# A change to a kernel

A Trainium2 kernel in raw Bass. Each change is traced through the code before it is run; then its result is given, and at the end why.

## The inputs

The reference program's inputs, by name, type and shape:

~~~text
x: float32 [8, 256, 320]
ctx_768: float32 [8, 77, 192]
L0_xattn_Wq: float32 [320, 320]
L0_xattn_Wk: float32 [192, 320]
L0_xattn_Wv: float32 [192, 320]
L0_xattn_Wq_ca: float32 [4, 320]
L0_xattn_Wk_ca: float32 [192, 320]
L0_xattn_Wv_ca: float32 [192, 320]
L0_xattn_Wout: float32 [320, 320]
L0_xattn_b_out: float32 [320]
L1_xattn_Wq: float32 [320, 320]
L1_xattn_Wk: float32 [192, 320]
L1_xattn_Wv: float32 [192, 320]
L1_xattn_Wo: float32 [320, 320]
L1_xattn_bo: float32 [320]
~~~

## The kernel

This version passes the check below. Parts that the changes do not touch are left out, as marked.

~~~python
import concourse.bass as bass
from concourse import mybir
from contextlib import ExitStack
import numpy as np
B, SQ, H = 8, 256, 320
CTX, CAD, T = 77, 192, 4
QT = SQ // 128
CK = CAD // 2
HEADS0, D0, KEYS0 = 8, 40, CTX - T
HEADS1, D1, KEYS1 = 20, 16, CTX
HG0 = [3, 3, 2]
G0 = [h * D0 for h in HG0]
CCOL = HEADS0 * CAD
NC = CCOL // 128
PAIRS = HEADS0 // 2
HT = HEADS0 * T
SCALE0, SCALE1 = float(D0) ** -0.5, float(D1) ** -0.5
CA_ROW = 96
STACK = 9
WQ0C, WOC, WQ1C = H + CA_ROW - G0[2] + HT, 384, 384
KB, XK = 220, HEADS0 * (D0 + 1) + 24
HEADS_OF_TILE = [[0, 2, 4], [1, 3, 5], [6, 7]]
STRIPS1 = [(t, s) for t in range(3) for s in range(4)]
SLOTS, LAST = B + 2, B - 1
KT0 = 3 * WQ0C
def offsets(sizes):
    return [sum(sizes[:i]) for i in range(len(sizes))]
GO0, HO0 = offsets(G0), offsets(HG0)
SMALL = {"ident": 128, "head0": 3, "head8k": 24, "head8v": 24, "head96": HEADS0, "par": 2, "bias1": 3}
def job_order():
    out = []
    def jobs(batch, name, *idx):
        out.extend((name, i, batch) for i in (idx or (0,)))
# ... lines 34 to 113 left out
JOB = job_order()
# ... lines 115 to 142 left out
def xattn_kernel(nc, t):
    f32, f32r, bf16 = mybir.dt.float32, mybir.dt.float32r, mybir.dt.bfloat16
    ALU, ACT, AX = mybir.AluOpType, mybir.ActivationFunctionType, mybir.AxisListType.X
    es = ExitStack()
    with es:
        def sb(name, shape, dt=f32):
            return es.enter_context(nc.sbuf_tensor(name, shape, dt))
        def sem(name):
            return es.enter_context(nc.semaphore(name))
        def flat(buf):
            return buf if len(buf.shape) == 2 else buf[:, :, :].rearrange("p a n -> p (a n)")
        small = sb("small", [128, sum(SMALL.values())])
# ... lines 155 to 191 left out
        u0, u1, uc = sb("u0", [128, 4, SQ]), sb("u1", [128, 5, SQ]), sb("uc", [128, PAIRS, CAD])
        rb0, rb1, rbc = sb("rb0", [128, 3, SQ]), sb("rb1", [128, 3, SQ]), sb("rbc", [128, PAIRS, CAD])
        den0, rec0 = sb("den0", [128, 16]), sb("rec0", [128, 16])
        den1, rec1 = sb("den1", [128, 40]), sb("rec1", [128, 40])
# ... lines 196 to 201 left out
        def inside(buf, at=0, n=H):
            return buf[0:CK, at:at + 2 * n].rearrange("p (j n) -> p j n", j=2)
        kp1flat = flat(kp1)
        enc = flat(u1)[0:CK, 0:2 * B * CTX].rearrange("p (j b k) -> p j b k", j=2, b=B)
        wk0, wv0, wk1 = inside(v1, 3 * PAIRS * 128), inside(flat(atu1)), inside(flat(q1), 0, WQ1C)
        ca_whole = kp1flat[0:3 * HT, 0:B * CAD]
        wkca, wvca = (inside(kp1flat, B * CAD + 2 * H * i) for i in range(2))
        wv1 = inside(flat(rb1))
        wq0t = v1[0:120, 0:3 * PAIRS * 128].rearrange("p (g n) -> p g n", g=3)
        wq0w = prob[:, 0:3 * WQ0C].rearrange("p (g n) -> p g n", g=3)
        wo0w, wq1w, wo1w = (flat(x1all)[:, a:a + n].rearrange("p (g n) -> p g n", g=3)
                            for a, n in ((0, 3 * WOC), (3 * WOC, 3 * WQ1C), (0, 3 * H)))
        kt0lo = prob[0:120, KT0:KT0 + 3 * B * KEYS0].rearrange("p (b g k) -> p b g k", g=3, b=B)
        sel_whole = flat(uc)[:, 0:6 * KEYS1]
        k2bd, v2bd = u0, atu0
        v2whi = flat(at1hi).rearrange("p (a n) -> p a n", a=2)
        v2wlo = flat(at0lo).rearrange("p (a n) -> p a n", a=2)
        spare = flat(xkeys)
        vz, onez = spare[0:KEYS1, 0:HEADS1 * 32], spare[0:KEYS1, HEADS1 * 32:HEADS1 * 32 + 64]
        whole, rden = u0[:, 0:3, :], flat(uc).rearrange("p (k q) -> p k q", q=SQ)
        lasthi, lastlo = at0hi, at0lo
        bank = [es.enter_context(nc.psum_tensor(f"bank{i}", [128, 512], f32)) for i in range(8)]
        def dram(name, shape):
            return nc.dram_tensor(name, shape, f32, kind="Internal").ap()
# ... lines 226 to 229 left out
        r0_d, r1_d, rc_d = dram("rec0_scratch", (2, 4 * SQ)), dram("rec1_scratch", (4, 5 * SQ)), dram("recc_scratch", (2, PAIRS * CAD))
        full = [sem(f"bank{i}_full") for i in range(8)]
        free = [sem(f"bank{i}_drained") for i in range(8)]
        enc_in, wk0_in, wv0_in, wkca_in, wk1_in, wv1_in, wq0t_in = (
            sem(n) for n in ("enc_loaded", "wk0_loaded", "wv0_loaded", "wkca_loaded", "wk1_loaded", "wv1_loaded", "wq0t_loaded"))
        wq0_in, wq1_in, wo0_in, wo1_in = (sem(n) for n in ("wq0_loaded", "wq1_loaded", "wo0_loaded", "wo1_loaded"))
        ca_in, small_in, sel_in, expand_in = (sem(n) for n in ("ca_loaded", "small_loaded", "sel_loaded", "expand_loaded"))
        whi_ready, wlo_ready, sel_ready = sem("weights_high_ready"), sem("weights_low_ready"), sem("sel_ready")
        ca_hi, ca_split = sem("ca_high"), sem("ca_split")
        khi_ready, k2v2_masked = sem("k0_high_ready"), sem("k2_v2_masked")
        v2whi_ready = sem("v2w_high_ready")
        pool_init, dve_init, k_st, v2w_st = sem("pool_buffers_initialised"), sem("dve_buffers_initialised"), sem("k0_stored"), sem("v2w_stored")
# ... lines 242 to 250 left out
        rb0_in, rb1_in, rbc_in = (sem(n) for n in ("rb0_spread", "rb1_spread", "rbc_spread"))
        at0_ready, u0_st, u1_st = (sem(n) for n in ("at0_normalised", "u0_stored", "u1_stored"))
        at0hi_ready, at0lo_ready, at1hi_ready, at1lo_ready = (sem(n) for n in ("at0hi_ready", "at0lo_ready", "at1hi_ready", "at1lo_ready"))
        at1_step = sem("at1_normalised")
        v2w_in, hsc_ready = sem("v2w_loaded"), sem("hsc_ready")
        xlo_step, x1lo_step, at1lo_step, at0lo_zero = (sem(n) for n in ("xlo_step", "x1lo_step", "at1lo_step", "at0lo_zeroed"))
        soft2, e2_ready, p2_ready = sem("soft2_step"), sem("e2_ready"), sem("p2_ready")
        m_rounded, m_split = sem("negm1_rounded"), sem("negm1_split")
        vz_clear, vz_ready = sem("vz_cleared"), sem("vz_ready")
        lasthi_ready, lastlo_ready = sem("last_high_ready"), sem("last_low_ready")
        ex_hi, out_st = sem("expanded_high"), sem("out_stored")
        def is_full(eng, name, i, batch):
            n = JOB[name, i, batch]
            eng.wait_ge(full[n % 8], n // 8 + 1)
        def drained(eng, name, batch, *idx):
            for i in idx:
                n = JOB[name, i, batch]
                eng.wait_ge(free[n % 8], n // 8 + 1)
        def ps_of(name, i, batch):
            return bank[JOB[name, i, batch] % 8]
        def free_of(name, i, batch):
            return free[JOB[name, i, batch] % 8]
        def full_of(name, i, batch):
            return full[JOB[name, i, batch] % 8]
        block = es.enter_context(nc.Block())
        @block.sync
        def _(sp):
            def load_xt(b):
                sp.dma_start(xt[b % 2][:, :, :], t["xt"][b]).then_inc(xt_in, 16)
            def load_xkeys(b):
                sp.dma_start(flat(xkeys), t["xkeys"][b]).then_inc(xkeys_in, 16)
            def load_k0s(b):
                sp.dma_start(k0s[b % 2][0:2 * D0, :, :].bitcast(f32).rearrange("p (h g) k -> p h (g k)", g=3),
                             k_d.rearrange("(h d) v b n -> (d v) b h n", d=D0)[:, b]).then_inc(k0s_in[b % 2], 16)
                sp.dma_start(k0s[b % 2][2 * D0:3 * D0, :, :].bitcast(f32).rearrange("p (h g) k -> p h (g k)", g=3),
                             klo_d.rearrange("(h d) b n -> d b h n", d=D0)[:, b]).then_inc(k0s_in[b % 2], 16)
            def weight(dst, name, done):
                sp.dma_start(dst, t[name].rearrange("(j p) n -> p j n", p=CK)).then_inc(done, 16)
            sp.dma_start(enc.rearrange("p j b k -> p j (b k)"), t["enc"].rearrange("(j p) n -> p j n", p=CK)).then_inc(enc_in, 16)
            weight(wk0, "wk0", wk0_in)
            load_xt(0)
            sp.dma_start(wq0w, t["wq0"]).then_inc(wq0_in, 16)
            sp.dma_start(small[:, :], t["small"]).then_inc(small_in, 16)
            sp.dma_start(ca_whole, t["ca"]).then_inc(ca_in, 16)
            weight(wv0, "wv0", wv0_in)
            weight(wkca, "wkca", wkca_in)
            weight(wvca, "wvca", wkca_in)
            sp.dma_start(wo0w, t["wo0"]).then_inc(wo0_in, 16)
            sp.dma_start(wq0t, t["wq0t"]).then_inc(wq0t_in, 16)
            drained(sp, "K0", 0, *range(6))
            for dst, part in ((k_d[:, 0], kt0hi[:, :, :, :].bitcast(f32)), (k_d[:, 1], kt0hi[:, :, :, :].bitcast(f32)), (klo_d, kt0lo)):
                sp.dma_start(dst.rearrange("r b n -> r (b n)"), part.rearrange("p b g k -> p (b g k)")).then_inc(k_st, 16)
            for i in range(SLOTS):
                b, c, d, e = i, i - 1, i - 2, i - 3
                s1, s2, s3, s4 = b < B, 0 <= c < B, 0 <= d < B, 0 <= e < B
                def load_rows1():
                    sp.wait_ge(u1_st, 64 * (d + 1))
                    if d:
                        sp.wait_ge(at1lo_ready, d)
                    rows = u1_d.rearrange("s j d q -> (s j d) q")
                    sp.dma_start(atu1[:, 0:2, :], rows[0:256].rearrange("(a p) q -> p a q", p=128)).then_inc(at1u_in, 16)
                    for odd in range(2):
                        sp.dma_start(atu1[64 * odd:64 * odd + 64, 2, :], rows[256:320]).then_inc(at1u_in, 16)
                def spread_reciprocals1():
                    sp.wait_ge(rec1_st, 16 * (d + 1))
                    if d:
                        sp.wait_ge(at1hi_ready, d)
                    heads = r1_d.rearrange("s (j q) -> (s j) q", q=SQ)
                    for k in range(2):
                        sp.dma_start(rb1[:, k, :], heads[8 * k:8 * k + 8].unsqueeze(1).to_broadcast([8, D1, SQ])).then_inc(rb1_in, 16)
                    for odd in range(2):
                        sp.dma_start(rb1[64 * odd:64 * odd + 64, 2, :], heads[16:20].unsqueeze(1).to_broadcast([4, D1, SQ])).then_inc(rb1_in, 16)
                def gather_channel(n):
                    drained(sp, "CU", n, 0, 1)
                    sp.dma_start(denc[:, :], uc[D0:128:64, :, :]).then_inc(denc_in, 16)
                def store_out(n):
                    drained(sp, *(("OUT", n, 0, 1) if n < LAST else ("OUL", n, 0, 1, 2)))
                    sp.dma_start(t["out"][n], x1[n % 3]).then_inc(out_st, 16)
                def load_v2w(n):
                    sp.dma_start(wo0[96:128, :, 2, :].bitcast(f32), v_d[n]).then_inc(v2w_in, 16)
                def store_channel_reciprocals(n):
                    sp.wait_ge(recc_ready, n + 1)
                    sp.dma_start(rc_d.rearrange("e n -> (e n)").rearrange("(p n) -> p n", p=128), recc[:, :]).then_inc(recc_st, 16)
                def spread_channel_reciprocals(n):
                    sp.wait_ge(recc_st, 16 * (n + 1))
                    for odd in range(2):
                        sp.dma_start(rbc[64 * odd:64 * odd + 48, :, :].rearrange("p a c -> p (a c)"),
                                     rc_d[odd].unsqueeze(0).to_broadcast([48, PAIRS * CAD])).then_inc(rbc_in, 16)
                if s2 and s1:
# ... lines 340 to 360 left out
                def gather_layer1():
                    drained(sp, "PV1", d, 0, 1, 2)
                    sp.dma_start(den1[:, :], u1[D1:128:32, :, :]).then_inc(den1_in, 16)
# ... lines 364 to 369 left out
                if i == 0:
# ... lines 371 to 375 left out
                    sp.dma_start(wq1w, t["wq1"]).then_inc(wq1_in, 16)
                    sp.dma_start(flat(expand), t["expand"]).then_inc(expand_in, 16)
                if s3 and not s4:
                    gather_layer1()
# ... lines 380 to 434 left out
                    if b == LAST:
                        store_out(e)
                if d == LAST:
                    store_out(d)
            sp.wait_ge(out_st, 16 * B)
        @block.tensor
        def _(pe):
            mm, tr = nc.tensor.matmul, nc.tensor.transpose
            opened = [0]
            def use(name, i, batch):
                n = JOB[name, i, batch]
                assert n == opened[0], (name, i, batch)
                opened[0] += 1
                if n >= 8:
                    pe.wait_ge(free[n % 8], n // 8)
                return bank[n % 8]
            def products(out, whi, wlo, hi, lo, cols):
                for k in range(2):
                    mm(out, whi[:, k, cols], hi[:, k, :], start=k == 0, stop=False)
                    mm(out, whi[:, k, cols], lo[:, k, :], start=False, stop=False)
                    mm(out, wlo[:, k, cols], hi[:, k, :], start=False, stop=False)
                mm(out, whi[:, 2, cols], hi[:, 2, :], start=False, stop=False)
                return mm(out, wlo[:, 2, cols], hi[:, 2, :], start=False, stop=True)
            def setup_k0():
                pe.wait_ge(enc_in, 16)
                pe.wait_ge(wk0_in, 16)
                for i in range(6):
                    g, half = divmod(i, 2)
                    ps = use("K0", i, 0)
                    for j in range(2):
                        last = mm(ps[0:G0[g], 0:4 * KEYS0], wk0[:, j, GO0[g]:GO0[g] + G0[g]],
                                  enc[:, j, 4 * half:4 * half + 4, 0:KEYS0], start=j == 0, stop=j == 1)
                    last.then_inc(full_of("K0", i, 0), 1)
            def setup_k1():
                pe.wait_ge(wk1_in, 16)
                for i in range(6):
                    m, half = divmod(i, 2)
                    ps = use("K1", i, 0)
                    for j in range(2):
                        last = mm(ps[:, 0:4 * KEYS1], wk1[:, j, 128 * m:128 * m + 128], enc[:, j, 4 * half:4 * half + 4, :], start=j == 0, stop=j == 1)
                    last.then_inc(full_of("K1", i, 0), 1)
            def setup_v(name, w, keys, first, last_):
                for b in range(first, last_):
                    ps = use(name, b, 0)
                    for j in range(2):
                        last = mm(ps[0:keys, 0:H], enc[:, j, b, 0:keys], w[:, j, :], start=j == 0, stop=j == 1)
                    last.then_inc(full_of(name, b, 0), 1)
            def setup_ca():
                pe.wait_ge(wkca_in, 32)
                for i, w in enumerate((wkca, wvca)):
                    ps = use("CA", i, 0)
                    for g in range(3):
                        for j in range(2):
                            last = mm(ps[0:G0[g], g * B * T:(g + 1) * B * T], w[:, j, GO0[g]:GO0[g] + G0[g]],
                                      enc[:, j, :, KEYS0:CTX], start=j == 0, stop=j == 1)
                    last.then_inc(full_of("CA", i, 0), 1)
            def setup_ca_products():
# ... lines 492 to 508 left out
            for i in range(SLOTS):
                b, c, d, f = i, i - 1, i - 2, i - 3
                s1, s2, s3, s4 = b < B, 0 <= c < B, 0 <= d < B, 0 <= f < B
                def layer1_scores(first, last_):
                    jobs = [(use("SC1", j, d), j) + STRIPS1[j] for j in range(first, last_)]
                    heads = 2 if first < 8 else 1
                    for e in range(heads):
                        for ps, j, t_, s in jobs:
                            r = slice(32 * s, 32 * s + 32)
                            mm(ps[0:KEYS1, e * SQ:(e + 1) * SQ], kp1[r, d, (2 * t_ + e) * KEYS1:(2 * t_ + e + 1) * KEYS1], q1[r, t_, :], start=True, stop=False)
                        for ps, j, t_, s in jobs:
                            last = mm(ps[0:KEYS1, e * SQ:(e + 1) * SQ], sel[32 * s:32 * s + 12, 2 * t_ + e, :], mt1[32 * s:32 * s + 12, :],
                                      start=False, stop=True)
                            if e == heads - 1:
                                last.then_inc(full_of("SC1", j, d), 1)
                def ca_maxima(first, last_):
                    for j in range(first, last_):
                        ps = use("CS", j, b)
                        for e in range(2):
                            k = (2 * j + e) * 128
                            last = mm(ps[:, e * SQ:(e + 1) * SQ], cast[0:96, k:k + 128], gst[0:96, :], start=True, stop=True)
                        last.then_inc(full_of("CS", j, b), 1)
                def output_projection(k, f):
                    pe.wait_ge(at1hi_ready, f + 1)
                    pe.wait_ge(at1lo_ready, f + 1)
                    ps = use("OUT", k, f)
                    if k == 0:
                        for m in range(2):
                            last = products(ps[:, m * SQ:(m + 1) * SQ], wo1hi, wo1lo, at1hi, at1lo, slice(128 * m, 128 * m + 128))
                    else:
                        last = products(ps[0:64, 0:SQ], wo1hi, wo1lo, at1hi, at1lo, slice(256, 320))
                    last.then_inc(full_of("OUT", k, f), 1)
                def channel_products():
                    pe.wait_ge(hsc_ready, c + 1)
                    if c == 0:
                        drained(pe, "WK2", 0, 0, 1)
                    ps = use("S2", 0, c)
                    for half in range(2):
                        for p in range(PAIRS):
                            last = mm(ps[0:96, half * HT:(half + 1) * HT], uc[:, p, half * 96:(half + 1) * 96], wk2[:, p, c * HT:(c + 1) * HT],
                                      start=p == 0, stop=p == PAIRS - 1)
                    last.then_inc(full_of("S2", 0, c), 1)
                def expansion():
                    pe.wait_ge(p2_ready, c + 1)
                    if c == 0:
                        pe.wait_ge(expand_in, 16)
                    ps = use("EX", 0, c)
                    for half in range(2):
                        last = mm(ps[0:HT, 0:SQ], p2[:, half * HEADS0:(half + 1) * HEADS0, :].rearrange("p h t -> p (h t)"),
                                  expand[:, half, :], start=half == 0, stop=half == 1)
                    last.then_inc(full_of("EX", 0, c), 1)
                def output_projection_0():
                    if c == 0:
                        pe.wait_ge(whi_ready, 4)
                        pe.wait_ge(wlo_ready, 4)
                    pe.wait_ge(at0hi_ready, c + 1)
                    pe.wait_ge(at0lo_ready, c + 1)
                    pe.wait_ge(v2w_in, 16 * (c + 1))
                    outs = [use("O", m, c)[:, 0:SQ] for m in range(3)]
                    for m in range(3):
                        cols = slice(128 * m, 128 * m + 128)
                        for k in range(2):
                            mm(outs[m], wo0hi[0:120, k, cols], at0hi[0:120, k, :], start=k == 0, stop=False)
                            mm(outs[m], wo0hi[0:120, k, cols], at0lo[0:120, k, :], start=False, stop=False)
                            mm(outs[m], wo0lo[0:120, k, cols], at0hi[0:120, k, :], start=False, stop=False)
                    drained(pe, "EX", c, 0)
                    for m in range(3):
                        cols = slice(128 * m, 128 * m + 128)
                        mm(outs[m], wo0hi[:, 2, cols], at0hi[:, 2, :], start=False, stop=False)
                        mm(outs[m], wo0hi[:, 2, cols], at0lo[:, 2, :], start=False, stop=False)
                        mm(outs[m], wo0lo[:, 2, cols], at0hi[:, 2, :], start=False, stop=True).then_inc(full_of("O", m, c), 1)
                if d == LAST - 1:
                    output_projection(0, f)
                if i == 0:
                    setup_k0()
                    pe.wait_ge(whi_ready, 1)
                    pe.wait_ge(wlo_ready, 1)
                if s1:
                    pe.wait_ge(xhi_ready, b + 1)
                    pe.wait_ge(xlo_ready, b + 1)
                    ps = use("Q", 0, b)
                    for g in range(2):
                        last = products(ps[0:120, g * SQ:(g + 1) * SQ], wq0hi, wq0lo, xhi, xlo, slice(GO0[g], GO0[g] + 120))
                    last.then_inc(full_of("Q", 0, b), 1)
                if s3:
                    pe.wait_ge(m_split, d + 1)
                    ps = use("M1", 0, d)
                    for q in range(QT):
                        last = tr(ps[:, q * 128:(q + 1) * 128], negm1[:, q, :], ident[:, :])
                    last.then_inc(full_of("M1", 0, d), 1)
                if s2 and not s1:
                    channel_products()
                if s1:
                    ps = use("Q", 1, b)
                    products(ps[:, 0:SQ], wq0hi, wq0lo, xhi, xlo, slice(240, 368)).then_inc(full_of("Q", 1, b), 1)
                if i == 0:
                    pe.wait_ge(wv0_in, 16)
                    setup_v("V0", wv0, KEYS0, 0, 3)
                if i == 1:
# ... lines 608 to 615 left out
                def last_values(k):
                    drained(pe, "SC1", d, *range(4 * k, 4 * k + 4))
                    if k == 0:
                        pe.wait_ge(vz_ready, 1)
                    for name in ("DN", "PVD"):
                        ps = use(name, k, d)
                        for h2 in range(2):
                            for s in range(4):
                                h = 8 * k + 2 * (s if k < 2 else s % 2) + h2
                                w = onez[:, 32 * h2:32 * h2 + 32] if name == "DN" else vz[:, 32 * h:32 * h + 32]
                                last = mm(ps[32 * s:32 * s + 32, 0:SQ], w, p1[:, h, :], start=h2 == 0, stop=h2 == 1)
                        last.then_inc(full_of(name, k, d), 1)
# ... lines 628 to 644 left out
                if s1:
                    pe.wait_ge(q0hi_ready, b + 1)
                    pe.wait_ge(kbd0_ready, b + 1)
                    for j in range(3):
                        ps = use("SM", j, b)
                        for q, g in (((j, 0), (j, 1)) if j < 2 else ((0, 2), (1, 2))):
                            n, k = (KB, KB * g) if j < 2 else (146, 146 * q)
                            last = mm(ps[:, k:k + n], q0hi[0:G0[g], g, q * 128:(q + 1) * 128], kbd0[0:G0[g], KB * g:KB * g + n], start=True, stop=True)
                        last.then_inc(full_of("SM", j, b), 1)
                if i == 0:
# ... lines 655 to 659 left out
                def layer1_values(k):
                    drained(pe, "SC1", d, *range((9, 11, 12)[k]))
                    ps = use("PV1", k, d)
                    for a in range(2 if k < 2 else 1):
                        for s in range(4):
                            h = 5 * s + 2 * k + a
                            at = (d * HEADS1 + h) * 17
                            last = mm(ps[32 * s:32 * s + 32, a * SQ:(a + 1) * SQ], v1[0:KEYS1, at:at + 32], p1[:, h, :], start=True, stop=True)
                    last.then_inc(full_of("PV1", k, d), 1)
                if s3 and d < LAST:
# ... lines 670 to 696 left out
                if d == LAST:
# ... lines 698 to 706 left out
                    for m, (out, cols) in enumerate(outs):
                        mm(out, wo1hi[:, 2, cols], lasthi[:, 2, :], start=False, stop=False)
                        mm(out, wo1lo[:, 2, cols], lasthi[:, 2, :], start=False, stop=True).then_inc(full_of("OUL", m, d), 1)
                if s1:
                    pe.wait_ge(q0s_in, 48 * (b + 1))
                    pe.wait_ge(k0s_in[b % 2], 32 * (b // 2 + 1))
                    for j in range(4):
                        ps = use("SC0", j, b)
                        for e in range(2):
                            g, h = divmod(2 * j + e, 3)
                            last = mm(ps[0:KEYS0, e * SQ:(e + 1) * SQ], k0s[b % 2][0:121, 3 * h + g, :], q0s[:, 3 * h + g, :], start=True, stop=True)
                        last.then_inc(full_of("SC0", j, b), 1)
                    pe.wait_ge(mtc_in, 16 * (b + 1))
                    for k in range(3):
                        for q in range(QT):
                            ps = use("CT", 2 * k + q, b)
                            mm(ps[:, :], gst[:, q * 128:(q + 1) * 128], cast[:, k * 512:(k + 1) * 512], start=True, stop=True)\
                                .then_inc(full_of("CT", 2 * k + q, b), 1)
                    for k in range(2):
# ... lines 726 to 730 left out
                        for a in range(2):
                            for e in range(2):
                                h = 2 * (2 * k + a) + e
                                at = (b * HEADS0 + h) * 41
                                last = mm(ps[64 * e:64 * e + 64, a * SQ:(a + 1) * SQ], v0[:, at:at + 64], p0[:, h, :], start=True, stop=True)
                        last.then_inc(full_of("PV0", k, b), 1)
                def channel_values(j):
                    drained(pe, "CT", b, *(range(4), range(4, 6))[j])
                    ps = use("CU", j, b)
                    for e in range(2):
                        for k in range(QT):
                            for odd in range(2):
                                h = 4 * j + 2 * e + odd
                                last = mm(ps[64 * odd:64 * odd + 64, e * CAD:(e + 1) * CAD], xkeys[:, k, (D0 + 1) * h:(D0 + 1) * h + 64],
                                          pc[:, k, h * CAD:(h + 1) * CAD], start=k == 0, stop=k == QT - 1)
                    last.then_inc(full_of("CU", j, b), 1)
# ... lines 747 to 763 left out
                if s2:
# ... lines 765 to 767 left out
                    for q in range(QT):
                        banks = [use("SM1", 4 * q + s, c) for s in range(4)]
                        for t_, s in STRIPS1:
                            r = slice(32 * s, 32 * s + 32)
                            n = 2 * KEYS1 if t_ < 2 else KEYS1
                            last = mm(banks[s][:, t_ * 154:t_ * 154 + n], q1[r, t_, q * 128:(q + 1) * 128], kp1[r, c, 2 * t_ * KEYS1:2 * t_ * KEYS1 + n], start=True, stop=True)
                            if t_ == 2:
                                last.then_inc(full_of("SM1", 4 * q + s, c), 1)
                if b < LAST:
                    channel_values(1)
        @block.scalar
        def _(act):
            def copy(out, in_):
                return nc.scalar.activation(out, in_, ACT.Copy)
            def split_x(b):
                act.wait_ge(xt_in, 16 * (b + 1))
                copy(flat(xhi), flat(xt[b % 2])).then_inc(xhi_ready, 1)
            def layer1_exp(d):
                for j in range(12):
                    h, n = (2 * j, 2) if j < 8 else (8 + j, 1)
                    is_full(act, "SC1", j, d)
                    nc.scalar.activation(p1[:, h:h + n, :].rearrange("p h q -> p (h q)"), ps_of("SC1", j, d)[0:KEYS1, 0:n * SQ], ACT.Exp, scale=SCALE1)\
                        .then_inc(free_of("SC1", j, d), 1)
            split_x(0)
            act.wait_ge(wq0_in, 16)
            copy(flat(wq0hi), wq0w.rearrange("p g n -> p (g n)")).then_inc(whi_ready, 1)
            act.wait_ge(dve_init, 1)
            for i in range(6):
                g, half = divmod(i, 2)
                is_full(act, "K0", i, 0)
                copy(kt0hi[0:G0[g], 4 * half:4 * half + 4, g, :], ps_of("K0", i, 0)[0:G0[g], 0:4 * KEYS0].rearrange("p (b k) -> p b k", b=4))\
                    .then_inc(khi_ready, 1)
            for i in range(SLOTS):
                b, c, d, f = i, i - 1, i - 2, i - 3
                s1, s2, s3, s4 = b < B, 0 <= c < B, 0 <= d < B, 0 <= f < B
                if s1:
                    is_full(act, "Q", 0, b)
                    copy(q0hi[0:120, 0:2, :].rearrange("p g q -> p (g q)"), ps_of("Q", 0, b)[0:120, :]).then_inc(q0hi_ready, 1)
                    is_full(act, "Q", 1, b)
                    ps = ps_of("Q", 1, b)
                    copy(gst[0:HT, :], ps[CA_ROW:CA_ROW + HT, 0:SQ]).then_inc(g_hi, 1)
                    copy(q0hi[0:G0[2], 2, :], ps[0:G0[2], 0:SQ]).then_inc(q0hi2_ready, 1)
                    act.wait_ge(g_hi, b + 1)
                    copy(gst[2 * HT:3 * HT, :], gst[0:HT, :].bitcast(f32)).then_inc(g_copied, 1)
                if i == 0:
                    act.wait_ge(wo0_in, 16)
                    copy(wo0hi, wo0w).then_inc(whi_ready, 1)
                    for k in range(B):
                        is_full(act, "V0", k, 0)
                        copy(v0[:, 328 * k:328 * k + 328].rearrange("p (h d) -> p h d", d=41)[:, :, 0:D0],
                             ps_of("V0", k, 0)[0:KEYS0, 0:H].rearrange("p (h d) -> p h d", d=D0)).then_inc(free_of("V0", k, 0), 1)
                    for half in range(2):
                        is_full(act, "WK2", half, 0)
# ... lines 821 to 831 left out
                def copy_rows():
                    act.wait_ge(at0_ready, c + 1)
                    copy(at0hi[0:120, 0:2, :], atu0[0:120, 0:2, :])
                    copy(at0hi[0:80, 2, :], atu0[0:80, 2, :]).then_inc(at0hi_ready, 1)
                def exp2():
                    drained(act, "S2", c, 0)
                    nc.scalar.activation(e2[:, :, :], sh2[:, :, :], ACT.Exp, scale=SCALE0).then_inc(e2_ready, 1)
# ... lines 839 to 845 left out
                def copy_values(k):
                    n = 2 if k < 2 else 1
                    is_full(act, "PV1", k, d)
                    copy(u1[:, 2 * k:2 * k + n, :].rearrange("p a q -> p (a q)"), ps_of("PV1", k, d)[:, 0:n * SQ]).then_inc(free_of("PV1", k, d), 1)
# ... lines 850 to 875 left out
                    def channel_exp(k):
                        for q in range(QT):
                            j = 2 * k + q
                            is_full(act, "CT", j, b)
                            nc.scalar.activation(pc[:, q, k * 512:(k + 1) * 512], ps_of("CT", j, b)[:, :], ACT.Exp, scale=SCALE0)\
                                .then_inc(free_of("CT", j, b), 1)
# ... lines 882 to 890 left out
                def copy_channel():
                    for j in range(2):
                        is_full(act, "CU", j, b)
                        copy(uc[:, 2 * j:2 * j + 2, :].rearrange("p a c -> p (a c)"), ps_of("CU", j, b)[:, 0:2 * CAD]).then_inc(free_of("CU", j, b), 1)
                if b == LAST:
                    drained(act, "S2", c, 0)
                    copy_channel()
                if s2:
                    is_full(act, "Q1", 0, c)
                    copy(q1[:, 0:2, :].rearrange("p a q -> p (a q)"), ps_of("Q1", 0, c)[:, :]).then_inc(free_of("Q1", 0, c), 1)
                    is_full(act, "Q1", 1, c)
                    copy(q1[:, 2, :], ps_of("Q1", 1, c)[:, 0:SQ]).then_inc(free_of("Q1", 1, c), 1)
                if i and b + 1 < B:
                    split_x(b + 1)
                if b < LAST:
                    if c >= 0:
                        drained(act, "S2", c, 0)
                    else:
                        act.wait_ge(sel_ready, 1)
                    copy_channel()
                if i == 0:
                    act.wait_ge(wq1_in, 16)
                    copy(flat(wq1hi), wq1w.rearrange("p g n -> p (g n)")).then_inc(whi_ready, 1)
                    act.wait_ge(wo1_in, 16)
                    copy(flat(wo1hi), wo1w.rearrange("p g n -> p (g n)")).then_inc(whi_ready, 1)
        @block.vector
        def _(dve):
            tt, cp = nc.vector.tensor_tensor, nc.vector.tensor_copy
            def reduce_max_neg(out, in_):
                return nc.vector.tensor_reduce(out=out, in_=in_, axis=AX, op=ALU.max, negate=True)
            nc.vector.memset(rbc[:, :, :].rearrange("p a c -> p (a c)"), 1.0)
            nc.vector.memset(gst[96:97, :].bitcast(f32), 1.0)
            nc.vector.memset(negm1[:, :, :], 0.0)
            nc.vector.memset(q0hi[64:120, 2, :].bitcast(f32), 0.0)
            nc.vector.memset(q0lo[64:120, 2, :].bitcast(f32), 0.0)
            nc.vector.memset(at0hi[64:96, 2, :].bitcast(f32), 1.0)
            nc.vector.memset(kt0hi[64:120, :, 2, :].bitcast(f32), 0.0)
            nc.vector.memset(kt0lo[64:120, :, 2, :], 0.0)
            nc.vector.memset(negm0[:, :, :, :], 0.0)
            for buf in k0s:
                last = nc.vector.memset(buf[96:128, :, :].bitcast(f32), 1.0)
            last.then_inc(dve_init, 1)
            dve.wait_ge(whi_ready, 1)
            tt(flat(wq0lo), wq0w.rearrange("p g n -> p (g n)"), flat(wq0hi).bitcast(f32), ALU.subtract).then_inc(wlo_ready, 1)
            for i in range(6):
                g, half = divmod(i, 2)
                dve.wait_ge(khi_ready, i + 1)
                tt(kt0lo[0:G0[g], 4 * half:4 * half + 4, g, :], ps_of("K0", i, 0)[0:G0[g], 0:4 * KEYS0].rearrange("p (b k) -> p b k", b=4),
                   kt0hi[0:G0[g], 4 * half:4 * half + 4, g, :].bitcast(f32), ALU.subtract).then_inc(free_of("K0", i, 0), 1)
            def mask_ca(i, mask, dst):
                is_full(dve, "CA", i, 0)
                for g in range(3):
                    r = G0[g]
                    last = tt(dst[0:r, g, :].rearrange("p (b h t) -> p b h t", b=B, h=HEADS0),
                              ps_of("CA", i, 0)[0:r, g * B * T:(g + 1) * B * T].rearrange("p (b t) -> p b t", t=T).unsqueeze(2).to_broadcast([r, B, HEADS0, T]),
                              mask[0:r, g, :].unsqueeze(1).unsqueeze(3).to_broadcast([r, B, HEADS0, T]), ALU.mult)
                last.then_inc(free_of("CA", i, 0), 1)
            for i in range(SLOTS):
                b, c, d, f = i, i - 1, i - 2, i - 3
                s1, s2, s3, s4 = b < B, 0 <= c < B, 0 <= d < B, 0 <= f < B
                def ca_maxima(*idx):
                    for j in idx:
                        is_full(dve, "CS", j, b)
                        reduce_max_neg(negmc[:, 2 * j:2 * j + 2], ps_of("CS", j, b)[:, :].rearrange("p (e k) -> p e k", e=2))\
                            .then_inc(free_of("CS", j, b), 1)
                def layer1_maxima(q):
                    for s in range(4):
                        is_full(dve, "SM1", 4 * q + s, c)
                        reduce_max_neg(negm1[:, q, 32 * s:32 * s + 5], ps_of("SM1", 4 * q + s, c)[:, 0:5 * KEYS1].rearrange("p (h k) -> p h k", k=KEYS1))\
                            .then_inc(free_of("SM1", 4 * q + s, c), 1)
                def layer1_out(k, f):
                    drained(dve, "O", f, 0, 1, 2)
                    is_full(dve, "OUT", k, f)
                    for m in (0, 1) if k == 0 else (2,):
                        r = 128 if m < 2 else 64
                        last = nc.vector.scalar_tensor_tensor(out=x1[f % 3][0:r, m, :], in0=ps_of("OUT", k, f)[0:r, (m % 2) * SQ:(m % 2 + 1) * SQ],
                                                              scalar=bias1[0:r, m:m + 1], in1=x1[f % 3][0:r, m, :], op0=ALU.add, op1=ALU.add)
                    last.then_inc(free_of("OUT", k, f), 1)
                def layer0_rows():
                    dve.wait_ge(at0u_in, 48 * (c + 1))
                    dve.wait_ge(rb0_in, 48 * (c + 1))
                    tt(atu0[0:120, 0:2, :], atu0[0:120, 0:2, :], rb0[0:120, 0:2, :], ALU.mult)
                    tt(atu0[0:80, 2, :], atu0[0:80, 2, :], rb0[0:80, 2, :], ALU.mult).then_inc(at0_ready, 1)
                def channel_reciprocals(n):
                    dve.wait_ge(denc_in, 16 * (n + 1))
                    nc.vector.reciprocal(recc[:, :], denc[:, :]).then_inc(recc_ready, 1)
                def layer1_reciprocals():
                    dve.wait_ge(den1_in, 16 * (d + 1))
                    nc.vector.reciprocal(rec1[:, :], den1[:, :]).then_inc(rec1_ready, 1)
                def layer1_rows(n):
                    dve.wait_ge(at1u_in, 48 * (n + 1))
                    dve.wait_ge(rb1_in, 64 * (n + 1))
                    tt(flat(atu1), flat(atu1), flat(rb1), ALU.mult).then_inc(at1_step, 1)
                    dve.wait_ge(at1_step, n + 1)
                    cp(flat(at1hi), flat(atu1)).then_inc(at1hi_ready, 1)
                def layer0_reciprocals():
                    dve.wait_ge(den0_in, 16 * (b + 1))
                    nc.vector.reciprocal(rec0[:, :], den0[:, :]).then_inc(rec0_ready, 1)
                if s3:
                    is_full(dve, "M1", 0, d)
# ... lines 991 to 1023 left out
                if s2 and s1:
                    dve.wait_ge(rbc_in, 32 * (c + 1))
                    tt(flat(uc), flat(uc), flat(rbc), ALU.mult).then_inc(hsc_ready, 1)
                if i == 0:
                    mask_ca(0, head8k, k2bd)
# ... lines 1029 to 1033 left out
                if s2:
                    is_full(dve, "S2", 0, c)
                    s2t = ps_of("S2", 0, c)[0:96, 0:2 * HT].rearrange("p (h t) -> p h t", t=T)
                    nc.vector.reduce_max(mx2[:, :], s2t, AX).then_inc(soft2, 1)
                    dve.wait_ge(soft2, 3 * c + 1)
                    tt(sh2[:, :, :], s2t, mx2[:, :].unsqueeze(2).to_broadcast([96, 2 * HEADS0, T]), ALU.subtract).then_inc(free_of("S2", 0, c), 1)
                if d == LAST - 1:
                    layer1_out(0, f)
                if s2:
                    dve.wait_ge(e2_ready, c + 1)
                    nc.vector.reduce_sum(sum2[:, :], e2[:, :, :], AX).then_inc(soft2, 1)
                    dve.wait_ge(soft2, 3 * c + 2)
                    nc.vector.reciprocal(rc2[:, :], sum2[:, :]).then_inc(soft2, 1)
                    dve.wait_ge(soft2, 3 * c + 3)
                    tt(p2[:, :, :], e2[:, :, :], rc2[:, :].unsqueeze(2).to_broadcast([96, 2 * HEADS0, T]), ALU.mult).then_inc(p2_ready, 1)
                if s4 and s1:
                    layer1_out(0, f)
                if i == 0:
# ... lines 1052 to 1055 left out
                    dve.wait_ge(sel_in, 16)
                    cp(flat(sel), sel_whole).then_inc(sel_ready, 1)
                if i == 1:
                    for k in range(6):
                        m, half = divmod(k, 2)
                        is_full(dve, "K1", k, 0)
                        for e in range(2 if m < 2 else 1):
                            last = nc.vector.tensor_scalar(kp1[:, 4 * half:4 * half + 4, (2 * m + e) * KEYS1:(2 * m + e + 1) * KEYS1],
                                                           ps_of("K1", k, 0)[:, 0:4 * KEYS1].rearrange("p (b k) -> p b k", k=KEYS1),
                                                           par[:, e:e + 1], None, ALU.mult)
# ... lines 1066 to 1074 left out
                if s2:
# ... lines 1076 to 1080 left out
                    drained(dve, "O", c, 0, 1, 2)
                    cp(flat(x1hi), flat(x1[c % 3])).then_inc(x1hi_ready, 1)
                if d == LAST - 1:
                    layer1_reciprocals()
# ... lines 1085 to 1091 left out
                if d == LAST:
                    for k in range(3):
                        is_full(dve, "DN", k, d)
                        nc.vector.reciprocal(rden[:, k, :], ps_of("DN", k, d)[:, 0:SQ]).then_inc(free_of("DN", k, d), 1)
                        drained(dve, "DN", d, k)
                        is_full(dve, "PVD", k, d)
                        tt(whole[:, k, :], ps_of("PVD", k, d)[:, 0:SQ], rden[:, k, :], ALU.mult).then_inc(free_of("PVD", k, d), 1)
                if d == LAST:
# ... lines 1100 to 1102 left out
                    for m, r in enumerate((128, 128, 64)):
                        is_full(dve, "OUL", m, d)
                        nc.vector.scalar_tensor_tensor(out=x1[d % 3][0:r, m, :], in0=ps_of("OUL", m, d)[0:r, 0:SQ], scalar=bias1[0:r, m:m + 1],
                                                       in1=x1[d % 3][0:r, m, :], op0=ALU.add, op1=ALU.add).then_inc(free_of("OUL", m, d), 1)
                if b < LAST:
# ... lines 1108 to 1117 left out
        def _(pool):
# ... lines 1119 to 1121 left out
            def split_x(b):
                pool.wait_ge(xhi_ready, b + 1)
                tt(flat(xlo), flat(xt[b % 2])[:, 0:2 * SQ], flat(xhi)[:, 0:2 * SQ].bitcast(f32), ALU.subtract).then_inc(xlo_step, 1)
                pool.wait_ge(xlo_step, b + 1)
                tt(xhi[64:128, 2, :], xt[b % 2][64:128, 2, :], xhi[64:128, 2, :].bitcast(f32), ALU.subtract).then_inc(xlo_ready, 1)
                pool.wait_ge(xlo_ready, b + 1)
            def build_cast(b):
                tt(cast[0:96, :].rearrange("p (h c) -> p h c", c=CAD), ca[:, b, :].bitcast(f32).unsqueeze(1).to_broadcast([96, HEADS0, CAD]),
                   head96[0:96, :].unsqueeze(2).to_broadcast([96, HEADS0, CAD]), ALU.mult).then_inc(cast_ready, 1)
            def build_kbd0(b):
                for g in range(3):
                    r, h = G0[g], HG0[g]
                    last = tt(kbd0[0:r, KB * g:KB * g + h * KEYS0].rearrange("p (h k) -> p h k", k=KEYS0),
                              kt0hi[0:r, b, g, :].bitcast(f32).unsqueeze(1).to_broadcast([r, h, KEYS0]),
                              head0[0:r, 0:h].unsqueeze(2).to_broadcast([r, h, KEYS0]), ALU.mult)
                last.then_inc(kbd0_ready, 1)
            def split_weight(hi, lo, whole, loaded, n):
                pool.wait_ge(loaded, 16)
                pool.wait_ge(whi_ready, n)
                tt(lo, whole, hi.bitcast(f32), ALU.subtract).then_inc(wlo_ready, 1)
            split_x(0)
            pool.wait_ge(ca_in, 16)
            caf = ca[:, :, :].rearrange("p b c -> p (b c)")
            nc.gpsimd.tensor_copy(caf, ca_whole).then_inc(ca_hi, 1)
            pool.wait_ge(ca_hi, 1)
            tt(caf[64:96, :], ca_whole[64:96, :], caf[64:96, :].bitcast(f32), ALU.subtract).then_inc(ca_split, 1)
            pool.wait_ge(ca_split, 1)
            pool.wait_ge(small_in, 16)
            build_cast(0)
            pool.wait_ge(khi_ready, 6)
            build_kbd0(0)
            split_weight(wo0hi, wo0lo, wo0w, wo0_in, 2)
            for i in range(SLOTS):
                c, f = i - 1, i - 3
                b, d, s2 = i, i - 2, 0 <= c < B
                if i == 1:
                    drained(pool, "WK2", 0, 0, 1)
                    nc.gpsimd.memset(v1[0:KEYS1, 0:B * HEADS1 * 17].rearrange("p (a d) -> p a d", d=17)[:, :, 16:17], 1.0)
                    nc.gpsimd.memset(v1[0:KEYS1, B * HEADS1 * 17:], 0.0).then_inc(pool_init, 1)
                    pool.wait_ge(pool_init, 2)
                    pool.wait_ge(v2w_st, 32)
                    nc.gpsimd.memset(at0lo[64:96, 2, :].bitcast(f32), 0.0).then_inc(at0lo_zero, 1)
                    pool.wait_ge(at0lo_zero, 1)
                    split_weight(wq1hi[:, :, :], wq1lo[:, :, :], wq1w, wq1_in, 3)
                    split_weight(wo1hi[:, :, :], wo1lo[:, :, :], wo1w, wo1_in, 4)
                if f == LAST - 1:
                    for k in range(2):
                        pool.wait_ge(lasthi_ready, k + 1)
                        tt(lastlo[:, k, :], whole[:, k, :], lasthi[:, k, :].bitcast(f32), ALU.subtract).then_inc(lastlo_ready, 1)
                    pool.wait_ge(lastlo_ready, 2)
                    pool.wait_ge(lasthi_ready, 3)
                    tt(lasthi[64:128, 2, :], whole[64:128, 2, :], lasthi[64:128, 2, :].bitcast(f32), ALU.subtract).then_inc(lastlo_ready, 1)
                if i == B:
                    is_full(pool, "CU", 0, LAST)
# ... lines 1176 to 1185 left out
                    pool.wait_ge(rbc_in, 32 * (c + 1))
                    tt(flat(uc), flat(uc), flat(rbc), ALU.mult).then_inc(hsc_ready, 1)
                if s2:
                    pool.wait_ge(at0hi_ready, c + 1)
# ... lines 1190 to 1196 left out
                if s2:
                    pool.wait_ge(x1hi_ready, c + 1)
                    tt(flat(x1lo), flat(x1[c % 3])[:, 0:2 * SQ], flat(x1hi)[:, 0:2 * SQ].bitcast(f32), ALU.subtract).then_inc(x1lo_step, 1)
                    pool.wait_ge(x1lo_step, c + 1)
                    tt(x1hi[64:128, 2, :], x1[c % 3][64:128, 2, :], x1hi[64:128, 2, :].bitcast(f32), ALU.subtract).then_inc(x1lo_ready, 1)
# ... lines 1202 to 1205 left out
                if 0 <= d < LAST:
                    pool.wait_ge(at1hi_ready, d + 1)
                    tt(flat(at1lo), flat(atu1)[:, 0:2 * SQ], flat(at1hi)[:, 0:2 * SQ].bitcast(f32), ALU.subtract).then_inc(at1lo_step, 1)
                    pool.wait_ge(at1lo_step, d + 1)
                    tt(at1hi[64:128, 2, :], atu1[64:128, 2, :], at1hi[64:128, 2, :].bitcast(f32), ALU.subtract).then_inc(at1lo_ready, 1)
# ... lines 1211 to 1213 left out
_OUT = (B, 128, 3, SQ)
def kernel(**inputs):
# ... lines 1216 to 1219 left out
    def tiles(w, sizes, double):
        out = np.zeros((128, len(sizes), w.shape[1]), np.float32)
        for g, o in enumerate(offsets(sizes)):
            out[0:sizes[g], g] = w[o:o + sizes[g]]
        if double:
            out[64:128, 2] = out[0:64, 2]
        return out
# ... lines 1227 to 1263 left out
    for name, v in arrays.items():
        feed["in_" + name] = np.ascontiguousarray(v, dtype=np.float32)
        t[name] = nc.dram_tensor("in_" + name, v.shape, f32, kind="ExternalInput").ap()
    t["out"] = nc.dram_tensor("out_t", _OUT, f32, kind="ExternalOutput").ap()
# ... lines 1268 to 1272 left out
~~~

## The check

Each version is built for the chip and then run in the instruction-level simulator with its race detector on. The run must end, and the outputs must be finite and agree with the reference within bounds. A version can fail by a data race, a semaphore race, a deadlock, NaN or inf, wrong values, a read of memory that it has not written, or a refusal by the build. The simulator fills memory that was never written with NaN and refuses most reads of bytes that still belong to an earlier tile. The race detector takes semaphore waits and drains, with what follows from them, as order. Queue order serves between TensorE's matmuls and transposes, except in the row-tile case below; on another engine it does not order a compute instruction's write after an earlier compute instruction's read, whatever the distance. It also counts as data races, when nothing orders them, two engines on one PSUM bank and 32-partition quadrant, reads included; two matmuls from different row tiles of one tiling mode into one bank and quadrant; and two Pool instructions in which different Q7 cores both read or both write the same 16 partitions, the cores being counted from each operand's start partition. A wait on an engine's compute instruction covers its earlier compute instructions. Most reads of SBUF or PSUM bytes last written under another tensor's name are refused, padding included.

## Change 1, to the kernel above

~~~diff
--- before.py
+++ after.py
@@ -272,6 +272,8 @@
             return free[JOB[name, i, batch] % 8]
         def full_of(name, i, batch):
             return full[JOB[name, i, batch] % 8]
+        enc2_in = sem("enc_second_half_loaded")
+        ones_ready = sem("ones_ready")
         block = es.enter_context(nc.Block())
         @block.sync
         def _(sp):
@@ -286,8 +288,13 @@
                              klo_d.rearrange("(h d) b n -> d b h n", d=D0)[:, b]).then_inc(k0s_in[b % 2], 16)
             def weight(dst, name, done):
                 sp.dma_start(dst, t[name].rearrange("(j p) n -> p j n", p=CK)).then_inc(done, 16)
-            sp.dma_start(enc.rearrange("p j b k -> p j (b k)"), t["enc"].rearrange("(j p) n -> p j n", p=CK)).then_inc(enc_in, 16)
+            def load_enc(half):
+                n = 4 * CTX
+                sp.dma_start(enc[:, :, 4 * half:4 * half + 4, :].rearrange("p j b k -> p j (b k)"),
+                             t["enc"].rearrange("(j p) n -> p j n", p=CK)[:, :, n * half:n * half + n]).then_inc((enc_in, enc2_in)[half], 16)
             weight(wk0, "wk0", wk0_in)
+            load_enc(0)
+            load_enc(1)
             load_xt(0)
             sp.dma_start(wq0w, t["wq0"]).then_inc(wq0_in, 16)
             sp.dma_start(small[:, :], t["small"]).then_inc(small_in, 16)
@@ -456,10 +463,11 @@
                 mm(out, whi[:, 2, cols], hi[:, 2, :], start=False, stop=False)
                 return mm(out, wlo[:, 2, cols], hi[:, 2, :], start=False, stop=True)
             def setup_k0():
-                pe.wait_ge(enc_in, 16)
                 pe.wait_ge(wk0_in, 16)
                 for i in range(6):
-                    g, half = divmod(i, 2)
+                    half, g = divmod(i, 3)
+                    if g == 0:
+                        pe.wait_ge((enc_in, enc2_in)[half], 16)
                     ps = use("K0", i, 0)
                     for j in range(2):
                         last = mm(ps[0:G0[g], 0:4 * KEYS0], wk0[:, j, GO0[g]:GO0[g] + G0[g]],
@@ -580,6 +588,9 @@
                 if d == LAST - 1:
                     output_projection(0, f)
                 if i == 0:
+                    pe.wait_ge(ones_ready, 1)
+                    for _ in range(5):
+                        mm(bank[7][:, 0:SQ], flat(rbc)[:, 0:128], flat(rbc)[:, 0:SQ], start=True, stop=True)
                     setup_k0()
                     pe.wait_ge(whi_ready, 1)
                     pe.wait_ge(wlo_ready, 1)
@@ -793,7 +804,7 @@
             copy(flat(wq0hi), wq0w.rearrange("p g n -> p (g n)")).then_inc(whi_ready, 1)
             act.wait_ge(dve_init, 1)
             for i in range(6):
-                g, half = divmod(i, 2)
+                half, g = divmod(i, 3)
                 is_full(act, "K0", i, 0)
                 copy(kt0hi[0:G0[g], 4 * half:4 * half + 4, g, :], ps_of("K0", i, 0)[0:G0[g], 0:4 * KEYS0].rearrange("p (b k) -> p b k", b=4))\
                     .then_inc(khi_ready, 1)
@@ -918,7 +929,7 @@
             tt, cp = nc.vector.tensor_tensor, nc.vector.tensor_copy
             def reduce_max_neg(out, in_):
                 return nc.vector.tensor_reduce(out=out, in_=in_, axis=AX, op=ALU.max, negate=True)
-            nc.vector.memset(rbc[:, :, :].rearrange("p a c -> p (a c)"), 1.0)
+            nc.vector.memset(rbc[:, :, :].rearrange("p a c -> p (a c)"), 1.0).then_inc(ones_ready, 1)
             nc.vector.memset(gst[96:97, :].bitcast(f32), 1.0)
             nc.vector.memset(negm1[:, :, :], 0.0)
             nc.vector.memset(q0hi[64:120, 2, :].bitcast(f32), 0.0)
@@ -933,7 +944,7 @@
             dve.wait_ge(whi_ready, 1)
             tt(flat(wq0lo), wq0w.rearrange("p g n -> p (g n)"), flat(wq0hi).bitcast(f32), ALU.subtract).then_inc(wlo_ready, 1)
             for i in range(6):
-                g, half = divmod(i, 2)
+                half, g = divmod(i, 3)
                 dve.wait_ge(khi_ready, i + 1)
                 tt(kt0lo[0:G0[g], 4 * half:4 * half + 4, g, :], ps_of("K0", i, 0)[0:G0[g], 0:4 * KEYS0].rearrange("p (b k) -> p b k", b=4),
                    kt0hi[0:G0[g], 4 * half:4 * half + 4, g, :].bitcast(f32), ALU.subtract).then_inc(free_of("K0", i, 0), 1)
@@ -1148,7 +1159,7 @@
             pool.wait_ge(ca_split, 1)
             pool.wait_ge(small_in, 16)
             build_cast(0)
-            pool.wait_ge(khi_ready, 6)
+            pool.wait_ge(khi_ready, 3)
             build_kbd0(0)
             split_weight(wo0hi, wo0lo, wo0w, wo0_in, 2)
             for i in range(SLOTS):
~~~

### Trace

1. Hunks in order.
 - New semaphores enc2_in and ones_ready.
 - SP: the single enc DMA becomes wk0, then load_enc(0) and load_enc(1), touching u1 bytes, enc_in and enc2_in.
 - PE setup_k0: i now maps to (half, g) by divmod(i, 3), with one enc wait per half.
 - PE: five matmuls into bank 7, reading rbc, after ones_ready.
 - ACT and DVE K0 loops: same remapping, touching kt0hi, kt0lo, khi_ready and banks 0 to 5.
 - DVE: the rbc memset increments ones_ready.
 - Pool: khi_ready wait falls from 6 to 3 before build_kbd0(0).

2. Semaphores. Both are made by `sem(...)` before the Block and before any engine body uses them. Each has one producer: enc2_in gets 16 from load_enc(1), and ones_ready gets 1 from the memset. The printed declarations, plus the left-out ones, stay below the 256 on the core, of which some are reserved, so two more likely fit.

3. Does the split DMA move the same bytes? enc is flat(u1)[0:96, 0:1232] viewed p, j=2, b=8, k=77. The slice `4 * half:4 * half + 4` keeps b stride 77 and k stride 1, so (b k) merges to 308 and the destination is [96, 2, 308]. The source is [96, 2, 616] sliced at 308*half, giving columns 0:308 and 308:616. The old copy mapped n onto (b k) in order, so batch 4 starts at 4*77 = 308 on both sides. All 1232 elements are covered once, with no overlap. Partitions are in dim 0, and later dims stay inside the row.

4. Can one half's wait be met by the other half's increments? The Trainium skill's DMA page warns that two DMAs in flight on one semaphore can meet a wait early. Here `(enc_in, enc2_in)[half]` gives each its own, and both waits are for the full 16. The weights DMA has wk0_in. No semaphore is shared.

5. PE reads of enc. i=0: half 0, g 0, wait enc_in 16, reads batches 0..3. i=2: g 2, still half 0. i=3: half 1, g 0, wait enc2_in 16, reads batches 4..7. i=5: half 1, g 2. G0 = [120, 120, 80] and GO0 = [0, 120, 240], so the wk0 slices end at 320. Later enc readers on PE (V0, V1, CA, K1) are issued after both waits. u1 is later overwritten by ACT in copy_values after full of PV1, whose PE instruction follows these waits and reads, so DMA write, PE read and ACT write are chained. Any other enc_in wait would sit in left-out lines and is not guessed at.

6. Do the three K0 loops agree? PE, ACT and DVE all use `half, g = divmod(i, 3)`. Trip 0 is rows 0:120, batches 0..3, g 0. Trip 3 is batches 4..7, g 0. Trip 5 is rows 0:80, batches 4..7, g 2. Job index i still opens in order 0..5, so the `assert n == opened[0]` sequence is unchanged. Each loop's widths are 4*73 = 292 columns. All 2*3 blocks are filled. SP stores kt0hi and kt0lo only after `drained(sp, "K0", 0, *range(6))`, where every DVE increment follows khi_ready i+1. The stores therefore see all six blocks.

7. PSUM sharing between ACT and DVE in a K0 bank: ACT reads bank i and increments khi_ready, and DVE waits khi_ready i+1 before reading bank i. ACT may then be in bank i+1 while DVE is in bank i. Distinct banks do not collide.

8. Memsets of rows 64:120 in g 2. g 2 now arrives at trip 2 instead of 4. ACT has `act.wait_ge(dve_init, 1)` before the loop. That increment is on the last memset, covering earlier ones. DVE's kt0lo write over its own memset of rows 64:80 waits khi_ready, which follows ACT's dve_init wait. The chain covers trip 2 too.

9. Does Pool's khi_ready 3 suffice? build_kbd0(0) reads `kt0hi[0:r, b, g, :]` with b = 0 and g = 0, 1, 2. Trips 0, 1 and 2 write exactly batches 0..3 of g 0, 1, 2, so value 3 means all are done. ACT trips 3..5 may run meanwhile, but write batches 4..7, which are disjoint bytes, and the batch axis is outside g, so even the spans per partition do not meet.

10. What else did the wait for 6 protect? Later build_kbd0(b) for b = 4..7 needs trips 3..5. Directly after comes split_weight(wo0hi, ..., 2), with `pool.wait_ge(whi_ready, n)` for 2. ACT's second whi_ready increment is the wo0hi copy at i == 0, issued after all six K0 copies. A wait on an engine's compute instruction covers its earlier compute instructions, so the later builds are ordered. The kbd0 write itself depends on no K0 read. Its padding initialisation is not among printed lines and does not change.

11. Warm-up operands. `flat(rbc)` is [128, 768] fp32; lhsT takes [128, 128], rhs [128, 256], output bank[7][:, 0:256] fp32, 1 KiB in one bank. Both inputs are SBUF and the output is PSUM, which is legal. The DVE memset writes 1.0 to all 128 partitions and 768 columns, and PE waits ones_ready on that very instruction, so no unwritten bytes are read.

12. Who next writes rbc? spread_channel_reciprocals DMAs into it after recc_st, from recc_ready, from denc_in, issued after CU is drained, which needs full of CU from PE. That PE instruction follows the warm-up, so the write after read is ordered.

13. Who next touches bank 7? K0 takes jobs 0..5, Q 0 is job 6, Q 1 is job 7. Job 7 has n < 8, so no free wait, but it is PE after PE. The warm-up contracts 128 rows and products also uses the full 128, so no differing row tiles meet in bank 7. The PSUM page says a first matmul with the flag clears has_written over its bank and quadrants and overwrites. Q 1 opens with `start=k == 0` over ps[:, 0:256] with 128 output columns of weight (240:368), so the whole warmed area is replaced. ACT reads bank 7 only after full[7], whose first increment is Q 1's last matmul. The warm-up carries no increment, so full[7] still counts one per job.

14. Deadlock? ones_ready comes from DVE's first instruction with nothing before it. The SP DMAs are issued before any SP wait. ACT's xt_in and wq0_in waits and DVE's whi_ready wait do not need PE. The K0 chain is PE to ACT to DVE, with no back edge since jobs 0..5 need no free bank. No cycle appears. The loop variable `_` is local to the tensor body and hides nothing used there.

15. Weighing. No fault was found on the printed lines. The riskiest new access is Pool's earlier read of kt0hi, with its later batches; `half, g = divmod(i, 3)` closes the first and the whi_ready 2 wait closes the rest. Next is the unsignalled write to bank 7, closed by PE queue order and Q 1's start flag. Left-out lines remain a small risk. The forecast is that the version will pass.

Verdict before the run: it passes the check (chance of passing: 92 in 100).

### Result

The version passed the check. It also gave the right result on a Trainium2 chip.

## Why change 1 passed

A near version failed with a semaphore race:

~~~text
SemaphoreRace: PE (I-589) waits for semaphore $116 enc_loaded >= 16, which can be met by SP (I-53) (incremented it to 16) and also by SP (I-54) (incremented it to 32): on hardware the wait may pass after either.
~~~

From that version to this one:

~~~diff
--- before.py
+++ after.py
@@ -273,4 +273,5 @@
         def full_of(name, i, batch):
             return full[JOB[name, i, batch] % 8]
+        enc2_in = sem("enc_second_half_loaded")
         ones_ready = sem("ones_ready")
         block = es.enter_context(nc.Block())
@@ -291,5 +292,5 @@
                 n = 4 * CTX
                 sp.dma_start(enc[:, :, 4 * half:4 * half + 4, :].rearrange("p j b k -> p j (b k)"),
-                             t["enc"].rearrange("(j p) n -> p j n", p=CK)[:, :, n * half:n * half + n]).then_inc(enc_in, 16)
+                             t["enc"].rearrange("(j p) n -> p j n", p=CK)[:, :, n * half:n * half + n]).then_inc((enc_in, enc2_in)[half], 16)
             weight(wk0, "wk0", wk0_in)
             load_enc(0)
@@ -467,5 +468,5 @@
                     half, g = divmod(i, 3)
                     if g == 0:
-                        pe.wait_ge(enc_in, 16 * (half + 1))
+                        pe.wait_ge((enc_in, enc2_in)[half], 16)
                     ps = use("K0", i, 0)
                     for j in range(2):
~~~

The easiest place to break was the split load of `enc`. One DMA became two in flight from SP, and PE starts on batches 0 to 3 while batches 4 to 7 may still be landing. The line that keeps it right is `.then_inc((enc_in, enc2_in)[half], 16)`, paired with `pe.wait_ge((enc_in, enc2_in)[half], 16)` at `g == 0`: each semaphore has one producer, and each wait asks for its full 16.

The near version sent both halves to `enc_in` and waited for `16 * (half + 1)`. Its message names that pair: PE (I-589) waits for `enc_loaded >= 16`, which SP (I-53) or SP (I-54) can meet. The Trainium skill's DMA page states the rule: two DMAs in flight on one semaphore can fill each other's count, since the engines finish independently, so each in-flight DMA that is waited for separately needs its own semaphore. There the first K0 products could have read batches 0 to 3 before they had landed.

The earlier Pool read holds as well. After `khi_ready` 3, trips 0 to 2 have written batches 0 to 3 of all three g, and `build_kbd0(0)` reads only batch 0.

The trace in hindsight. Step 4 decided it: one semaphore per half, each waited to its full 16. Step 13 says "products also uses the full 128"; for its first two k that holds, and the k = 2 slice `whi[:, 2, cols]` is also 128 rows, so it stands. The recounts agree: 4*77 = 308, 4*73 = 292, and G0 = [120, 120, 80]. Step 5 left other `enc_in` waits, and step 10 the start of `kbd0`'s padding, to left-out lines; the pass settles both for the checker, and the correct chip run agrees. Step 13's job numbers for Q (6 and 7) rest on the left-out `job_order`, though the PE issue order supports them.

To carry over. When one DMA is split into parts that are in flight together and consumed separately, check that each part increments its own semaphore and that each wait asks for that part's full 16.
